# A change to a kernel

A Trainium2 kernel in raw Bass. Each change is traced through the code before it is run; then its result is given, and at the end why.

## The inputs

From the reference program:

~~~python
kernel_name = 'mk_adaln_d1_jaxref_r8_268de6'
~~~

The reference program's inputs, by name, type and shape:

~~~text
L0_attn_x: float32 [4, 512, 128]
L0_attn_norm_w: float32 [128]
L0_attn_in_w: float32 [512, 128]
L0_attn_in_b: float32 [512]
L0_attn_dwa_k: float32 [256, 1, 4]
L0_attn_dwa_b: float32 [256]
L0_attn_A: float32 [256, 16]
L0_attn_Bm: float32 [16, 256]
L0_attn_sym_k: float32 [256, 1, 9]
L0_attn_sym_b: float32 [256]
L0_attn_pw_w: float32 [256, 256]
L0_attn_pw_b: float32 [256]
L0_attn_ha_w: float32 [128, 256]
L0_attn_ha_b: float32 [128]
L0_attn_hb_w: float32 [128, 256]
L0_attn_hb_b: float32 [128]
L0_attn_fuse_w: float32 [256, 256]
L0_attn_fuse_b: float32 [256]
L0_attn_out_w: float32 [128, 256]
L0_attn_out_b: float32 [128]
L0_ffn_router_w: float32 [160, 128]
L0_ffn_expert_bias: float32 [160]
L0_ffn_w_gate: float32 [160, 64, 128]
L0_ffn_w_down: float32 [160, 128, 64]
L0_ffn_w_gate_shared: float32 [64, 128]
L0_ffn_w_down_shared: float32 [128, 64]
L0_c: float32 [4, 128]
L0_wmod: float32 [128, 768]
~~~

## The kernel

This version passes the check below. Parts that the changes do not touch are left out, as marked.

~~~python
from contextlib import ExitStack
import concourse.bass as bass
from concourse import mybir
F32 = mybir.dt.float32
F16 = mybir.dt.float16
I32 = mybir.dt.int32
U32 = mybir.dt.uint32
ALU = mybir.AluOpType
ACT = mybir.ActivationFunctionType
AX = mybir.AxisListType
P = 128
B, L, D = 4, 512, 128
DI = 2 * D
ML = DI // P
DS, DC = 16, 4
KS = 9
PADL = KS // 2
NT = L // P
E, TOPK, INTER = 160, 8, 64
ROUTED_SCALE = 2.5
PAIRS = E // 2
WS = 16.0
ES = 64.0
# ... lines 24 to 26 left out
PLACE = [i for g in GROUPS for i, _ in enumerate(g)]
# ... lines 28 to 40 left out
TBL = [sum(11 if len(g) > 1 else 7 for g in GROUPS[:h]) for h in range(PARTS + 1)]
XRING = 4
GRING = 2
WCOLS = 1024
# ... lines 45 to 52 stand in the diff
V = {}
_at = 0
for _n, _w in (("norm_w", 1), ("in_b", 4), ("dwa_b", ML), ("sym_b", ML), ("pw_b", ML),
               ("ha_b", 1), ("hb_b", 1), ("dwa_k", ML * DC), ("sym_k", ML * KS), ("A", ML * DS), ("BmT", ML * DS),
               ("cT", B), ("jcol", 1), ("phalf", 1), ("iota", E)):
# ... lines 58 to 60 left out
M = {}
# ... lines 62 to 67 left out
C = {}
# ... lines 69 to 73 left out
def walk(setup, att, piece, table, step, comb):
    setup(0)
    att(0, "stat")
# ... lines 77 to 107 stand in the diff
        for i in range(ahead, ahead + n):
            step(0, i)
        ahead += n
    for c in range(B):
        more = c + 1 < B
        now = ((0, 0, 0, 0), (0, 0, 0, 0), (2, 1, 1, 2), (3, 3, 2, 3))[c]
# ... lines 114 to 148 stand in the diff
        early(now[2])
        if more:
            att(c + 1, "ya")
        att(c, "page")
# ... lines 153 to 159 stand in the diff
    att(B - 1, "wk")
    for i in range(ahead, STEPS[0] + 2):
        step(0, i)
    done = 0
    for h in range(1, PARTS):
        at = {1: {10: 1, 15: 2, 20: 3, 24: 4}, 2: {5: 5, 9: 6, 12: 7, 16: 8, 19: 9, 23: 10, 26: 11}}[h]
# ... lines 166 to 172 left out
def build(nc, x, vecs, mats, wmod_d, outT_d, consts, rows, frow_d, symT, rsgT, sdT, idf_c, wg_d, wd_d, out):
    xs = [nc.dram_tensor(f"xs{h}", (XROWS[h], 2 * D), F16, kind="Internal").ap() for h in range(PARTS)]
    ys = [nc.dram_tensor(f"ys{h}", (XROWS[h], D), I32, kind="Internal").ap() for h in range(PARTS)]
    with ExitStack() as ctx:
        def sb(name, shape, dt=F32):
            return ctx.enter_context(nc.sbuf_tensor(name, shape, dt))
        def sem(name):
            return ctx.enter_context(nc.semaphore(name))
        bank = [ctx.enter_context(nc.psum_tensor(f"bank{i}", [P, 512], F32)) for i in range(8)]
        TB, A1, A2, A3, A4, XB, UB, YB = bank
        TBh, XBh = TB[:].bitcast(F16), XB[:].bitcast(F16)
        wg_h, wg_l = sb("wg_h", [P, PAIRS * P], F16), sb("wg_l", [P, PAIRS * P], F16)
        wd = sb("wd", [P, PAIRS * P])
# ... lines 186 to 192 left out
        win_h, win_l = sb("win_h", [P, DI], F16), sb("win_l", [P, DI], F16)
        wc_h, wc_l = sb("wc_h", [P, KS * DI], F16), sb("wc_l", [P, KS * DI], F16)
        wa_h, wa_l = sb("wa_h", [P, DC * DI], F16), sb("wa_l", [P, DC * DI], F16)
        wb = sb("wb", [P, ML, DI])
        wo = [sb(f"wo{i}", [P, ML, D]) for i in range(2)]
# ... lines 198 to 201 left out
        obg, ro_t = sb("obg", [64, D]), sb("ro_t", [64, D], F16)
        tmp_h = sb("tmp_h", [64, 3, DI], F16)
        inb2, nws = sb("inb2", [P, ML]), sb("nws", [P, 1])
        mod = sb("mod", [P, B, 6 * D])
        pool_a = sb("pool_a", [P, 3072])
        winf = pool_a[:, 3072 - 2 * DI:]
        res = sb("res", [P, B * NT, D])
        t1, h = sb("t1", [P, NT, D]), sb("h", [P, NT, D])
# ... lines 210 to 213 left out
        gate = attw[:, 1024:2048].rearrange("p (m l) -> p m l", m=ML)
        symr = attw[:]
        hl = [sb(f"hl{i}", [P, NT, 2 * D], F16) for i in range(2)]
        h2T = sb("h2T", [P, L])
# ... lines 218 to 241 left out
        ones_e, held, fresh, jump = (sb(n, [P, E]) for n in ("ones_e", "held", "fresh", "jump"))
# ... lines 243 to 250 left out
        mat = pool_a
        pool_b = sb("pool_b", [P, 2048])
# ... lines 253 to 263 stand in the diff
        bd_all = pool_d[:, 1024:2048]
        bd = [bd_all[:, 512 * i:512 * (i + 1)].rearrange("p (q s) -> p q s", q=GP) for i in range(2)]
        gmat, qmat = pool_d[:, 0:P], pool_d[:, P:P + DI]
        waf = pool_d[:, 384:640]
        ak, a1, bm4 = (pool_d[:, 640 + i * DI:640 + (i + 1) * DI].rearrange("p (m k) -> p m k", m=ML) for i in range(3))
# ... lines 269 to 275 stand in the diff
        def m(name, i=0, n=None):
            at, w = M[name]
            return mat[:, at + i:at + (w if n is None else i + n)]
        def k(name, rows=P):
            at, w = C[name]
# ... lines 281 to 290 stand in the diff
            "wt_set sd_ps t3_set one_e init_set state "
            "tbl tbl_ps tbl_ps2 tab_set sel_set "
# ... lines 293 to 295 left out
        s |= {f"ld_wg{i}": sem(f"ld_wg{i}") for i in range(PIECES // 2)}
# ... lines 297 to 300 left out
        def over(ap, n):
            return ap.rearrange("p (o e) -> p o e", o=1).broadcast_to([P, n, ap.shape[1]])
# ... lines 303 to 310 left out
        def nothing(*_):
# ... lines 312 to 316 left out
        def _(sp):
# ... lines 318 to 324 left out
            sp.dma_start(symr, symT.broadcast_to([P, KS * DI])).then_inc(s["ld_sym"], 16)
            sp.dma_start(idf[:], idf_c).then_inc(s["ld_idf"], 16)
            sp.dma_start(cst[:], consts).then_inc(s["ld_cst"], 16)
            sp.dma_start(outT[:], outT_d.rearrange("p (m d) -> p m d", m=ML)).then_inc(s["ld_outT"], 16)
            sp.dma_start(brow[:], rows.broadcast_to([P, E + D])).then_inc(s["ld_rows"], 16)
            sp.dma_start(frow, frow_d).then_inc(s["ld_frow"], 16)
            load_chunk(1)
            sp.dma_start(rsg[:], rsgT).then_inc(s["ld_rsg"], 16)
            sp.dma_start(sdf[:], sdT).then_inc(s["ld_sd"], 16)
            load_chunk(2)
            load_chunk(3)
            for i in range(PIECES):
                sp.dma_start(wd[:, i * WCOLS:(i + 1) * WCOLS], wg_d[:, i * WCOLS:(i + 1) * WCOLS]).then_inc(s[f"ld_wg{i // 2}"], 16)
            def clear(h_):
# ... lines 339 to 352 stand in the diff
            clear(2)
            def load(h_, i):
                g = G0[h_] + i
                r = g % XRING
                if g >= XRING:
                    sp.wait_ge(s["tr_ps"], g - XRING + 1)
                sp.dma_start(xg[r], xs[h_][i * SLOTS:(i + 1) * SLOTS].rearrange("(q p) d -> p q d", p=P))\
                    .then_inc(ld_x[r], 16)
            def store(h_, i):
                g = G0[h_] + i
                sp.wait_ge(s["y_set"], g + 1)
                if i >= STATIC:
                    sp.wait_ge(s["y1_set"], O0[h_] + i - STATIC + 1)
# ... lines 366 to 368 left out
            def step(h_, i):
                if i == 0:
                    for c in GROUPS[h_]:
                        sp.wait_ge(s[f"scat{c}"], 16 * NT * TOPK)
                    if h_ == 0:
                        sp.wait_ge(s["wb_set"], 1)
# ... lines 375 to 380 left out
            def comb(n):
                sp.wait_ge(s["ot_set"], n + 1)
                sp.dma_start(ov[n], ot[n % 2][:]).then_inc(s[f"out_st{n % 2}"], 16)
            walk(nothing, nothing, nothing, nothing, step, comb)
            for i in range(2):
                sp.wait_ge(s[f"out_st{i}"], 16 * B * NT // 2)
# ... lines 387 to 399 stand in the diff
                            g.tensor_scalar(ak[:, mm, 32 * q:32 * q + DS], v("A", mm * DS, DS),
                                            v("dwa_k", mm * DC + q), None, ALU.mult)
                            g.tensor_copy(bm4[:, mm, 32 * q:32 * q + DS], v("BmT", mm * DS, DS))
                        for q in (0, 32):
                            g.tensor_scalar(scol[:, mm, q:q + KS], v("sym_k", mm * KS, KS), v("in_b", ML + mm), None,
                                            ALU.mult)
# ... lines 406 to 458 stand in the diff
                    if PLACE[c] == 0:
                        pool.wait_ge(s[f"zeroed{h_}"], 16 * ZEROS[h_])
                    pool.wait_ge(s["hl_lo"], c + 1)
                    for t in (2, 3, 0, 1):
                        if t % 2 == 0:
                            pool.wait_ge(s["idx_set"], 2 * c + 2 - t // 2)
                        for q in range(TOPK):
                            g.indirect_dma_start(xs[h_], bass.IndirectOffsetOnAxis(ap=idx[:, c * NT + t, q:q + 1], axis=0),
                                                 hl[c % 2][:, t, :], None).then_inc(s[f"scat{c}"], 16)
            def comb(n):
# ... lines 469 to 477 left out
                    pool.wait_ge(s["comb_read"], n - GRING + 1)
                for q in range(TOPK):
# ... lines 480 to 486 stand in the diff
            def rows_of(b):
                act.wait_ge(s["mod_ps"], 2 * b + 1)
                a(mod[:, b, 0:512], XB[:], ACT.Copy).then_inc(s["mod_half"], 1)
                act.wait_ge(s["mod_ps"], 2 * b + 2)
                a(mod[:, b, 512:768], UB[:, 0:256], ACT.Copy).then_inc(s["mod_half"], 1)
            def taps_hi(q):
                w = slice(q * KS * DI // SYMQ, (q + 1) * KS * DI // SYMQ)
                act.wait_ge(s["sym_set"], q + 1)
                a(wc_h[:, w], symr[:, w], ACT.Copy).then_inc(s["wc_hi"], 1)
            def setup(n):
                if n == 0:
                    act.wait_ge(s["ld_vec"], 16)
                    a(scb, v("cT", 0, B).rearrange("p (b o) -> p b o", o=1).broadcast_to([P, B, P]), ACT.Silu)\
                        .then_inc(s["scb_set"], 1)
                    rows_of(0)
                elif n == 2:
# ... lines 503 to 510 stand in the diff
                    a(tmp_h[32:64, 0], A3[32:64, 0:DI], ACT.Copy, scale=ES).then_inc(s["sc_hi"], 1)
                    act.wait_ge(s["winf_set"], 2)
                    a(win_h[:], winf[:, 0:DI], ACT.Copy).then_inc(s["win_hi"], 1)
                elif n == 7:
                    act.wait_ge(s["nws_set"], 2)
                    for i, bk in enumerate((XB, UB)):
                        act.wait_ge(s["wk_ps"], i + 1)
                        a(wa_h[:, 512 * i:512 * (i + 1)], bk[:], ACT.Identity, scale=nws[:, 0:1]).then_inc(s["wa_hi"], 1)
                    act.wait_ge(s["rows_ps"], 1)
                    a(rdwa[0:32], YB[0:32, 256:512], ACT.Copy, scale=WS)
                    a(tmp_h[32:64, 1], YB[32:64, 256:512], ACT.Copy, scale=WS).then_inc(s["rows_hi"], 1)
                    act.wait_ge(s["wb_ps"], 1)
                    a(wb[:].rearrange("p m o -> p (m o)"), TB[:], ACT.Copy, scale=WS).then_inc(s["wb_set"], 1)
                elif n == 8:
                    act.wait_ge(s["ld_rows"], 16)
                    a(rrtr[0:32], ebias[0:32], ACT.Copy, scale=ES)
# ... lines 527 to 534 stand in the diff
                    a(wg_h[:, w], wd[:, w], ACT.Copy, scale=ES).then_inc(s["w_hi"], 1)
# ... lines 536 to 550 stand in the diff
                    last.then_inc(s["sq_set"], 1)
                elif n == "rms":
# ... lines 553 to 555 left out
                elif n == "orow":
                    act.wait_ge(s["rout_set"], 3 * c + 1)
                    a(rout[c % 2][0:32], obg[0:32], ACT.Copy, scale=ES)
                    a(ro_t[32:64], obg[32:64], ACT.Copy, scale=ES).then_inc(s["rout_set"], 1)
                elif n == "turn":
                    act.wait_ge(s["pads"], 5)
                    act.wait_ge(s["hnT_ps"], c + 1)
                    if c >= 2:
                        act.wait_ge(s["y_ps"], 2 * (c - 2) + 2)
                    a(hnT[c % 2][:, :, PADL:PADL + L], TBh.rearrange("p (a l) -> p a l", a=2), ACT.Copy)\
                        .then_inc(s["hnT_set"], 1)
                elif n in ("silu0", "silu1"):
# ... lines 568 to 571 left out
                    a(s32[:, q, :], (A1, A2)[q][:], ACT.Silu, scale=1.0 / ES).then_inc(s["s_set"], 1)
                elif n == "gate":
                    if c:
                        act.wait_ge(s["o_ps"], c)
                    for q in range(ML):
                        act.wait_ge(s["gate_ps"], c * ML + q + 1)
                        a(gate[:, q, :], (A3, A4)[q][:], ACT.Tanh, bias=inb2[:, q:q + 1], scale=0.5 / ES)\
                            .then_inc(s["gate_set"], 1)
                elif n == "h2":
                    act.wait_ge(s["nb2_set"], c + 1)
                    act.wait_ge(s["base_set"], min(c + 2, B))
# ... lines 583 to 588 stand in the diff
                    act.wait_ge(s["h2_set"], c * 2 + 2)
                    a(hl[c % 2][:, :, 0:D], h[:], ACT.Copy).then_inc(s["hl_hi"], 1)
                    act.wait_ge(s["h2T_ps"], c + 1)
                    a(h2T[:], TB[:], ACT.Copy).then_inc(s["h2T_set"], 1)
                elif n == "logit":
                    if c >= 2:
                        act.wait_ge(s["wk_set"], (c - 1) * NT * TOPK)
                    for q in range(2):
                        act.wait_ge(s["lg_ps"], 2 * c + q + 1)
                        a(pr[c % 2][:, 2 * q:2 * q + 2, :],
                          (A4, A3)[q][:, 0:2 * E].rearrange("p (n e) -> p n e", n=2),
                          ACT.Sigmoid).then_inc(s["pr_set"], 1)
# ... lines 601 to 604 left out
            def step(h_, i):
# ... lines 606 to 640 left out
        def _(dve):
            e = nc.vector
            def newton(dst, src, eps, n):
                at, w = NEWTON * n, src.shape[1]
# ... lines 645 to 648 left out
                dve.wait_ge(s["newton"], at + 2)
                e.tensor_scalar(dst.bitcast(I32), i_, -1.0, BITS, ALU.mult, ALU.add).then_inc(s["newton"], 1)
                for i in range(3):
                    dve.wait_ge(s["newton"], at + 3 + 3 * i)
                    e.tensor_tensor(q_, dst, dst, ALU.mult).then_inc(s["newton"], 1)
                    dve.wait_ge(s["newton"], at + 4 + 3 * i)
                    e.scalar_tensor_tensor(out=q_, in0=q_, scalar=-0.5, in1=v_, op0=ALU.mult, op1=ALU.mult)\
                        .then_inc(s["newton"], 1)
                    dve.wait_ge(s["newton"], at + 5 + 3 * i)
                    e.scalar_tensor_tensor(out=dst, in0=q_, scalar=1.5, in1=dst, op0=ALU.add, op1=ALU.mult)\
                        .then_inc(s["newton"], 1)
                dve.wait_ge(s["newton"], at + NEWTON)
            def mod_of(b):
# ... lines 662 to 714 stand in the diff
                        e.scalar_tensor_tensor(out=wa_l[:, 512 * i:512 * (i + 1)], in0=bk[:], scalar=nws[:, 0:1],
                                               in1=wa_h[:, 512 * i:512 * (i + 1)], op0=ALU.mult, op1=ALU.subtract)\
                            .then_inc(s["wa_lo"], 1)
                    dve.wait_ge(s["rows_hi"], 1)
                    e.scalar_tensor_tensor(out=rdwa[32:64], in0=YB[32:64, 256:512], scalar=WS, in1=tmp_h[32:64, 1],
                                           op0=ALU.mult, op1=ALU.subtract).then_inc(s["rows_lo"], 1)
                elif n == 8:
                    dve.wait_ge(s["ld_cst"], 16)
                    e.tensor_scalar(hc[0][:], v("iota", 0, E), float(T0), float(T0), ALU.mult, ALU.add)
                    e.memset(run[0][:, 0:1], float(E))
                    e.tensor_copy(thr1[:], k("thr")).then_inc(s["init_set"], 1)
                    dve.wait_ge(s["rr_set"], 1)
# ... lines 727 to 737 stand in the diff
                if n == "stat":
                    all_ = range(c, B if c else 1)
                    w = slice(c * NT, (all_[-1] + 1) * NT)
# ... lines 741 to 749 left out
                    dve.wait_ge(s["aggr"], c + 1)
                    newton(rstd[:, w], mv[:, w, 1], 1e-5, nth(c, "rstd"))
# ... lines 752 to 758 stand in the diff
                        dve.wait_ge(s["base_set"], c)
                    e.tensor_tensor(h[:], t1[:], modr(c, 1), ALU.mult).then_inc(s["h_set"], 1)
                    dve.wait_ge(s["h_set"], c + 1)
                    e.tensor_tensor(h[:], h[:], modr(c, 0), ALU.add).then_inc(s["hn_set"], 1)
                elif n == "base":
                    dve.wait_ge(s["hn_set"], c + 1)
                    e.tensor_tensor(t1[:], h[:], modr(c, 2), ALU.mult).then_inc(s["u_set"], 1)
                    dve.wait_ge(s["u_set"], c + 1)
                    e.tensor_tensor(xc, t1[:], xc, ALU.add).then_inc(s["base_set"], 1)
# ... lines 768 to 778 stand in the diff
                    e.scalar_tensor_tensor(out=wo[c % 2][:], in0=outT[:], scalar=0.5 / WS, in1=modr(c, 2, ML),
                                           op0=ALU.mult, op1=ALU.mult).then_inc(s["wo_set"], 1)
                    dve.wait_ge(s["ld_sd"], 16)
# ... lines 782 to 792 stand in the diff
                elif n == "yb":
                    for q in range(ML):
                        dve.wait_ge(s["gate_set"], c * ML + q + 1)
                        dve.wait_ge(s["y_ps"], c * ML + q + 1)
                        e.scalar_tensor_tensor(out=gate[:, q, :], in0=gate[:, q, :], scalar=1.0, in1=(A1, A2)[q][:],
                                               op0=ALU.add, op1=ALU.mult).then_inc(s["gy_set"], 1)
                elif n == "h2":
                    dve.wait_ge(s["o_ps"], c + 1)
                    dve.wait_ge(s["base_set"], c + 1)
                    e.tensor_tensor(xc, A3[:].rearrange("p (n d) -> p n d", d=D), xc, ALU.add).then_inc(s["x2_set"], 1)
# ... lines 803 to 825 left out
                elif n == "wk":
# ... lines 827 to 838 left out
                    e.tensor_scalar(sme[:], sm[b][:], 1e-9, 1.0 / ROUTED_SCALE, ALU.add, ALU.mult).then_inc(s["rs_set"], 1)
                    dve.wait_ge(s["rs_set"], 2 * c + 1)
                    e.reciprocal(rs[:], sme[:]).then_inc(s["rs_set"], 1)
                    dve.wait_ge(s["rs_set"], 2 * c + 2)
                    dve.wait_ge(s["wk_set"], (c + 1) * NT * TOPK)
                    e.tensor_tensor(wt[:, tiles, :], wk[:], bc(rs[:], TOPK), ALU.mult).then_inc(s["wt_set"], 1)
                elif n == "mask":
                    b = c % 2
                    for t in range(NT):
                        dve.wait_ge(s["pr_set"], 2 * c + t // 2 + 1)
                        e.max(mx[:, t, :], pr[b][:, t, :]).then_inc(s["mx_set"], 1)
                    for t in range(NT):
                        dve.wait_ge(s["mx_set"], c * NT + t + 1)
# ... lines 852 to 855 left out
                elif n == "page":
                    b, i = c % 2, PLACE[c]
                    at = sum((6, 8)[j] for j in PLACE[:c])
# ... lines 859 to 921 left out
            def table(h_, stage):
# ... lines 923 to 926 left out
                    e.tensor_scalar(sel[h_][:], TB[:, OPAGES[h_]:2 * OPAGES[h_]], v("phalf"), None, ALU.is_equal)\
                        .then_inc(s["sel_set"], 1)
                    return
                at = TBL[h_]
# ... lines 931 to 954 left out
            def step(h_, i):
# ... lines 956 to 971 left out
            def comb(n):
                y = yg[n % GRING]
                at = 3 * n
                dve.wait_ge(s[f"gath{n % GRING}"], 16 * TOPK * (n // GRING + 1))
                dve.wait_ge(s["wt_set"], n // NT + 1)
                e.tensor_tensor(y, y, bc(wt[:, n, :], D), ALU.mult).then_inc(s["yw"], 1)
                dve.wait_ge(s["yw"], at + 1)
                e.tensor_tensor(y[:, 0:4], y[:, 0:4], y[:, 4:8], ALU.add).then_inc(s["yw"], 1)
                dve.wait_ge(s["yw"], at + 2)
                e.tensor_tensor(y[:, 0:2], y[:, 0:2], y[:, 2:4], ALU.add).then_inc(s["yw"], 1)
                dve.wait_ge(s["yw"], at + 3)
                e.tensor_tensor(zo[:], y[:, 0], y[:, 1], ALU.add).then_inc(s["comb_read"], 1)
                dve.wait_ge(s["comb_read"], n + 1)
                e.tensor_tensor(zo[:], zo[:], row(n // NT, 5), ALU.mult).then_inc(s["z_set"], 1)
                dve.wait_ge(s["z_set"], n + 1)
                if n >= 2:
# ... lines 988 to 994 stand in the diff
            turn = nc.tensor.transpose
            def split(dst, lhs, rhs, start=True, stop=True):
# ... lines 997 to 1000 left out
            def rows_of(b):
                if b:
                    pe.wait_ge(s["mod_half"], 2 * b)
                mm(XB[:], scb[:, b, :], wmod[:, 0:512]).then_inc(s["mod_ps"], 1)
                mm(UB[:, 0:256], scb[:, b, :], wmod[:, 512:768]).then_inc(s["mod_ps"], 1)
            def setup(n):
                if n == 0:
                    pe.wait_ge(s["ld_wmod"], 16)
# ... lines 1009 to 1037 left out
                elif n == 7:
# ... lines 1039 to 1041 left out
                    for q in range(DC):
                        last = mm((XB, UB)[q // 2][:, q % 2 * DI:(q % 2 + 1) * DI], wzT[:, q, :], waf)
                        if q % 2:
                            last.then_inc(s["wk_ps"], 1)
                    pe.wait_ge(s["cols_set"], 1)
                    pe.wait_ge(s["one_set"], 2)
                    pe.wait_ge(s["ld_frow"], 16)
                    mm(YB[0:64, 256:512], bzc, waf, start=True, stop=False)
                    mm(YB[0:64, 256:512], byc, m("fuseT", 0, DI), start=False, stop=False)
                    mm(YB[0:64, 256:512], jbc, m("fuseT", DI, DI), start=False, stop=False)
                    mm(YB[0:64, 256:512], one64, frow, start=False, stop=True).then_inc(s["rows_ps"], 1)
                    pe.wait_ge(s["hnT_set"], 1)
                    for q in range(ML):
                        last = mm(TB[:, q * DI:(q + 1) * DI], qmat[:, q * P:(q + 1) * P], m("fuseT", DI, DI))
                    last.then_inc(s["wb_ps"], 1)
# ... lines 1057 to 1062 stand in the diff
                    if ready and i % (KS // SYMQ) == 0:
                        pe.wait_ge(s["wc_lo"], i // (KS // SYMQ) + 1)
                    w = slice(i * DI + q * P, i * DI + (q + 1) * P)
                    split(bk[:], (w_h[:, w], w_l[:, w]),
                          (hn[:, 0, i + k0:i + k0 + L], hn[:, 1, i + k0:i + k0 + L]),
                          start=start and i == i0, stop=False)
            def att(c, n):
                hn = hnT[c % 2]
                if n == "turn":
                    pe.wait_ge(s["ld_cst"], 16)
                    pe.wait_ge(s["hr_lo"], c + 1)
                    if c == 1:
                        pe.wait_ge(s["wb_set"], 1)
# ... lines 1076 to 1082 left out
                    last.then_inc(s["hnT_ps"], 1)
                elif n in ("conv0a", "conv1a"):
                    q = int(n[4])
# ... lines 1086 to 1096 stand in the diff
                elif n == "gate":
                    if c:
                        pe.wait_ge(s["rank_read"], 2 * c)
                    else:
                        pe.wait_ge(s["win_lo"], 1)
                        pe.wait_ge(s["cols_set"], 1)
                    for q in range(ML):
                        w = slice(q * P, (q + 1) * P)
                        split((A3, A4)[q][:], (win_h[:, w], win_l[:, w]),
                              (hn[:, 0, PADL:PADL + L], hn[:, 1, PADL:PADL + L])).then_inc(s["gate_ps"], 1)
                elif n == "ya":
                    if c == 0:
                        pe.wait_ge(s["wa_lo"], 2)
                        pe.wait_ge(s["rows_lo"], 1)
# ... lines 1111 to 1181 left out
            def table(h_, stage):
# ... lines 1183 to 1189 left out
            at = {}
            def step(h_, i):
# ... lines 1192 to 1204 left out
                if 1 <= i <= STEPS[h_]:
# ... lines 1206 to 1208 left out
                    pe.wait_ge(s["xT_set"], g + 1)
                    if g:
# ... lines 1211 to 1218 stand in the diff
                            last = split(UB[:, c_], (wg_h[:, w], wg_l[:, w]), (x_[:, 0, c_], x_[:, 1, c_]))
                    else:
# ... lines 1221 to 1223 left out
                        _, at[g] = nc.values_load_multi_w_load_instructions(
# ... lines 1225 to 1259 left out
def kernel(**inputs):
# ... lines 1261 to 1292 left out
    wd = f["w_down"].reshape(PAIRS, 2, D, INTER).transpose(1, 3, 0, 2).reshape(P, PAIRS * D)
# ... lines 1294 to 1306 left out
~~~

## The check

Each version is built for the chip and then run in the instruction-level simulator with its race detector on. The run must end, and the outputs must be finite and agree with the reference within bounds. A version can fail by a data race, a semaphore race, a deadlock, NaN or inf, wrong values, a read of memory that it has not written, or a refusal by the build. The simulator fills memory that was never written with NaN and refuses most reads of bytes that still belong to an earlier tile.

## Change 1, to the kernel above

~~~diff
--- before.py
+++ after.py
@@ -45,8 +45,8 @@
 PIECES = PAIRS * P // WCOLS
 ZCOLS = 4096
 ZEROS = [n * 2 * D // P // ZCOLS for n in XROWS]
-ONPOOL = 6
 SYMQ = 3
+SPLIT = (6, 3)
 NEWTON = 12
 MAGIC = float(3 * 2 ** 22)
 BITS = 1597463007.0
@@ -77,31 +77,35 @@
     setup(1)
     att(0, "norm")
     setup(2)
-    att(0, "base")
+    att(0, "square")
     setup(3)
     att(0, "rms")
     setup(4)
+    att(0, "low")
     att(0, "turn")
     setup(5)
-    piece(0, 2)
     att(0, "conv0a")
+    setup(6)
     att(0, "conv0b")
-    setup(6)
     att(0, "silu0")
+    att(0, "wo")
     att(0, "conv1a")
+    att(0, "conv1b")
     setup(7)
+    att(0, "silu1")
+    att(0, "gate")
     att(0, "orow")
-    att(0, "conv1b")
-    att(0, "silu1")
-    piece(2, 4)
-    att(0, "gate")
+    att(0, "base")
     att(1, "stat")
+    piece(0, 4, 0, 0)
     att(1, "norm")
-    att(1, "base")
+    piece(0, 0, 0, 1)
     att(0, "ya")
     setup(8)
+    att(1, "square")
     att(1, "rms")
-    piece(4, 6)
+    att(1, "low")
+    piece(4, 6, 1, 1)
     ahead = 0
     def early(n):
         nonlocal ahead
@@ -114,35 +118,44 @@
         front = more and c > 0
         if front:
             att(c + 1, "norm")
+            att(c + 1, "square")
             att(c + 1, "base")
         att(c, "yb")
         if front:
             att(c + 1, "rms")
+            att(c + 1, "low")
+        elif more:
+            att(c + 1, "base")
         att(c, "o")
         if c and c - 1 in ENDS:
             table(ENDS.index(c - 1), 1)
         if more:
             att(c + 1, "turn")
-            att(c + 1, "orow")
-        if c == 0:
-            setup(9)
-            piece(6, 10)
+        if c == 1:
+            piece(0, 0, 6, 7)
         early(now[0])
         att(c, "h2")
         if more:
             att(c + 1, "conv0a")
         early(now[1])
+        if c == 0:
+            setup(9)
+        att(c, "sign")
         att(c, "turn2")
         att(c, "logit")
         if more:
             att(c + 1, "conv0b")
         if c:
             att(c - 1, "wk")
+            if more:
+                att(c + 1, "conv1a")
         else:
             setup(10)
         att(c, "mask")
+        if c == 0:
+            piece(6, 10, 1, 2)
+            att(c + 1, "conv1a")
         if more:
-            att(c + 1, "conv1a")
             att(c + 1, "conv1b")
             att(c + 1, "silu0")
             att(c + 1, "silu1")
@@ -153,7 +166,15 @@
         early(now[3])
         if more:
             att(c + 1, "gate")
+            att(c + 1, "wo")
         att(c, "weigh")
+        if more:
+            att(c + 1, "orow")
+        if c == 0:
+            setup(11)
+            piece(0, 0, 2, 6)
+        elif c == 1:
+            piece(0, 0, 7, 10)
         if c in ENDS:
             table(ENDS.index(c), 0)
     table(PARTS - 1, 1)
@@ -253,11 +274,11 @@
         ysb = [pool_b[:, 1024 * i:1024 * (i + 1)].rearrange("p (q d) -> p q d", d=D) for i in range(2)]
         wmod = pool_b[:, 0:6 * D]
         frow = pool_b[0:1, 6 * D:1024]
-        gmag, gsgn = ([pool_b[:, 1024 + (2 * j + i) * DI:1024 + (2 * j + i + 1) * DI].rearrange("p (k d) -> p k d", k=2)
-                       for j in range(2)] for i in range(2))
+        gmag, gsgn = (pool_b[:, 1024 + i * DI:1024 + (i + 1) * DI].rearrange("p (k d) -> p k d", k=2) for i in range(2))
         pool_c = sb("pool_c", [P, 2048])
         yg = [pool_c[:, 1024 * i:1024 * (i + 1)].rearrange("p (k d) -> p k d", k=TOPK) for i in range(GRING)]
         zero = pool_c[:].bitcast(F16)
+        dum = sb("dum", [P, 1])
         zo, ot = sb("zo", [P, D]), [sb(f"ot{i}", [P, D]) for i in range(2)]
         pool_d = sb("pool_d", [P, 2048])
         go = [pool_d[:, 512 * i:512 * (i + 1)] for i in range(2)]
@@ -269,7 +290,7 @@
         bzc, byc, jbc = (pool_d[:, 1408 + 64 * i:1472 + 64 * i] for i in range(3))
         scol = pool_d[:, 1600:1728].rearrange("p (m k) -> p m k", m=ML)
         one64, jb = pool_d[0:1, 1728:1792], pool_d[:, 1792:1793]
-        wzT = t1
+        wzT = h2T[:].rearrange("p (q d) -> p q d", q=DC)
         def v(name, i=0, n=1):
             at = V[name][0] + i
             return vec[:, at:at + n]
@@ -281,10 +302,10 @@
             return cst[0:rows, at:at + w]
         ebias, outb = brow[0:64, 0:E], brow[0:64, E:E + D]
         s = {n: sem(n) for n in (
-            "ld_vec ld_wmod ld_mat ld_outT ld_cst ld_rows ld_frow ld_sym ld_rsg ld_sd ld_idf ld_wd w_hi w_lo w_es w_dve x_in0 x_in1 x_in2 x_in3 "
+            "ld_vec ld_wmod ld_mat ld_outT ld_cst ld_rows ld_frow ld_sym ld_rsg ld_sd ld_idf ld_wd w_hi w_lo pool_zero x_in0 x_in1 x_in2 x_in3 "
             "zeroed0 zeroed1 zeroed2 zset pads wz_zero one_set bd_zero scb_set mod_ps mod_half mod_set wo_set "
             "ak_set fold1 fold1_sb jb_set fold2 fold2_sb fold3 fold3_sb cols_set wk_ps rout_set wa_hi wa_lo rows_ps rows_hi rows_lo "
-            "wb_ps wb_set sc_ps sc_hi sc_lo nws_set winf_set win_hi win_lo sym_set wc_hi wc_lo rr_set "
+            "wb_ps wb_set sc_ps sc_hi sc_lo nws_set winf_set win_hi win_lo sym_set wc_hi wc_lo rr_set table_set "
             "stats aggr nb_set t1_set newton h_set hn_set sq_set u_set base_set sdg_set hr_hi hr_lo hnT_ps hnT_set conv_ps s_set gate_ps gate_set "
             "y_ps gy_set o_ps x2_set stats2 aggr2 nb2_set t2_set hm_set h2_set hl_hi hl_lo h2T_ps h2T_set lg_ps pr_set sh_ps ss_set "
             "mx_set rp_set mask_set rk_ps rank_read pg past_set kx_set idx_set wk_set sm_set rs_set "
@@ -339,14 +360,10 @@
                 of = xs[h_].rearrange("(p r) d -> p (r d)", p=P)
                 for q in range(ZEROS[h_]):
                     sp.dma_start(of[:, q * ZCOLS:(q + 1) * ZCOLS], zero).then_inc(s[f"zeroed{h_}"], 16)
+            sp.wait_ge(s["zset"], 1)
+            clear(0)
             for i in range(PIECES):
-                if i < ONPOOL:
-                    sp.wait_ge(s["w_lo"], i + 1)
-                else:
-                    sp.wait_ge(s["w_dve"], i + 1 - ONPOOL)
-                if i == 0:
-                    sp.wait_ge(s["zset"], 1)
-                    clear(0)
+                sp.wait_ge(s["w_lo"], i + 1)
                 sp.dma_start(wd[:, i * WCOLS:(i + 1) * WCOLS], wd_d[:, i * WCOLS:(i + 1) * WCOLS]).then_inc(s["ld_wd"], 16)
                 if i == 5:
                     clear(1)
@@ -387,13 +404,15 @@
         @block.gpsimd
         def _(pool):
             g = nc.gpsimd
-            g.memset(pool_d[:, 640:1793], 0.0).then_inc(s["pads"], 1)
             for i in range(2):
                 g.memset(hnT[i][:, :, 0:PADL], 0.0).then_inc(s["pads"], 1)
                 g.memset(hnT[i][:, :, PADL + L:], 0.0).then_inc(s["pads"], 1)
             def setup(n):
                 if n == 0:
-                    pool.wait_ge(s["pads"], 1)
+                    g.memset(ones_e[:], 1.0).then_inc(s["one_e"], 1)
+                    pool.wait_ge(s["pool_zero"], 1)
+                    for i in (4, 36):
+                        g.memset(one64[:, i:i + 1], 1.0).then_inc(s["one_set"], 1)
                     pool.wait_ge(s["ld_vec"], 16)
                     for mm in range(ML):
                         for q in range(DC):
@@ -406,53 +425,6 @@
                             g.tensor_copy(scol[:, mm, q + KS:q + KS + 1], v("sym_b", mm))
                         last = g.tensor_copy(a1[:, mm, 32:32 + DS], v("A", mm * DS, DS))
                     last.then_inc(s["ak_set"], 1)
-                elif n == 3:
-                    pool.wait_ge(s["ld_mat"], 16)
-                    g.tensor_scalar(winf[:, DI:], m("in_wT", DI, DI), v("norm_w"), ES, ALU.mult, ALU.mult)\
-                        .then_inc(s["winf_set"], 1)
-                    g.tensor_scalar(winf[:, 0:DI], m("in_wT", 0, DI), v("norm_w"), ES, ALU.mult, ALU.mult)\
-                        .then_inc(s["winf_set"], 1)
-                    pool.wait_ge(s["ld_sym"], 16)
-                    pool.wait_ge(s["winf_set"], 2)
-                    for q in range(SYMQ):
-                        w = symr[:, q * KS * DI // SYMQ:(q + 1) * KS * DI // SYMQ].rearrange("p (t o) -> p t o", o=DI)
-                        g.tensor_tensor(w, w, over(winf[:, DI:], KS // SYMQ), ALU.mult).then_inc(s["sym_set"], 1)
-                    for i in (4, 36):
-                        g.memset(one64[:, i:i + 1], 1.0).then_inc(s["one_set"], 1)
-                    g.memset(zero, 0.0).then_inc(s["zset"], 1)
-                    g.memset(ones_e[:], 1.0).then_inc(s["one_e"], 1)
-                elif n == 4:
-                    mod_of(1)
-                elif n == 7:
-                    pool.wait_ge(s["wa_lo"], 2)
-                    pool.wait_ge(s["rows_lo"], 1)
-                    pool.wait_ge(s["wb_set"], 1)
-                    g.memset(bd_all, 0.0).then_inc(s["bd_zero"], 1)
-                elif n == 9:
-                    mod_of(2)
-                    mod_of(3)
-            def mod_of(b):
-                pool.wait_ge(s["mod_half"], 2 * b + 2)
-                gv = mod[:, b].rearrange("p (q j d) -> p q j d", q=2, j=3)
-                at = 5 + 6 * (b - 1)
-                pool.wait_ge(s["mod_set"], at)
-                g.tensor_scalar(gv[:, :, 1, :], gv[:, :, 1, :], 1.0, None, ALU.add).then_inc(s["mod_set"], 1)
-                g.tensor_scalar(gsgn[1], gv[:, :, 2, :], 0.0, 2.0, ALU.is_ge, ALU.mult).then_inc(s["mod_set"], 1)
-                pool.wait_ge(s["mod_set"], at + 2)
-                g.tensor_scalar(gsgn[1], gsgn[1], -1.0, None, ALU.add).then_inc(s["mod_set"], 1)
-                pool.wait_ge(s["mod_set"], at + 3)
-                g.tensor_tensor(gmag[1], gsgn[1], gv[:, :, 2, :], ALU.mult).then_inc(s["mod_set"], 1)
-                pool.wait_ge(s["mod_set"], at + 4)
-                g.tensor_scalar(gmag[1], gmag[1], 0.25, None, ALU.max).then_inc(s["mod_set"], 1)
-                pool.wait_ge(s["mod_set"], at + 5)
-                g.tensor_tensor(gv[:, :, 2, :], gsgn[1], gmag[1], ALU.mult).then_inc(s["mod_set"], 1)
-            def piece(i0, i1):
-                for i in range(i0, min(i1, ONPOOL)):
-                    w = slice(i * WCOLS, (i + 1) * WCOLS)
-                    pool.wait_ge(s["w_hi"], i + 1)
-                    g.tensor_scalar(wd[:, w], wd[:, w], ES, None, ALU.mult).then_inc(s["w_es"], 1)
-                    pool.wait_ge(s["w_es"], i + 1)
-                    g.tensor_tensor(wg_l[:, w], wd[:, w], wg_h[:, w], ALU.subtract).then_inc(s["w_lo"], 1)
             def att(c, n):
                 if n == "page":
                     h_ = PART[c]
@@ -480,7 +452,7 @@
                     g.indirect_dma_start(yg[n % GRING][:, q, :].bitcast(I32), None, ys[h_],
                                          bass.IndirectOffsetOnAxis(ap=idx[:, n, q:q + 1], axis=0))\
                         .then_inc(s[f"gath{n % GRING}"], 16)
-            walk(setup, att, piece, nothing, nothing, comb)
+            walk(setup, att, nothing, nothing, nothing, comb)
         @block.scalar
         def _(act):
             a = nc.scalar.activation
@@ -503,8 +475,8 @@
                     rows_of(1)
                 elif n == 4:
                     taps_hi(0)
+                    taps_hi(1)
                 elif n == 5:
-                    taps_hi(1)
                     taps_hi(2)
                     act.wait_ge(s["sc_ps"], 1)
                     a(rsym[0:32], A3[0:32, 0:DI], ACT.Copy, scale=ES)
@@ -527,8 +499,9 @@
                     a(tmp_h[32:64, 2, 0:E], ebias[32:64], ACT.Copy, scale=ES).then_inc(s["rr_set"], 1)
                 elif n == 9:
                     rows_of(2)
+                elif n == 10:
                     rows_of(3)
-            def piece(i0, i1):
+            def piece(i0, i1, *_):
                 for i in range(i0, i1):
                     w = slice(i * WCOLS, (i + 1) * WCOLS)
                     act.wait_ge(s[f"ld_wg{i // 2}"], 32)
@@ -536,15 +509,14 @@
             def att(c, n):
                 if n == "norm":
                     act.wait_ge(s["nb_set"], 1 + (c > 0))
-                    if c == 1:
-                        act.wait_ge(s["wk_ps"], 2)
-                    elif c:
+                    act.wait_ge(s["base_set"], c)
+                    if c >= 2:
                         act.wait_ge(s["kx_set"], 2 * (c - 1))
                     for t in range(NT):
                         w = slice(c * NT + t, c * NT + t + 1)
                         last = a(t1[:, t, :], res[:, c * NT + t, :], ACT.Identity, bias=nb[:, w], scale=rstd[:, w])
                     last.then_inc(s["t1_set"], 1)
-                elif n == "base":
+                elif n == "square":
                     act.wait_ge(s["hn_set"], c + 1)
                     for t in range(NT):
                         last = a(hr_h[:, t, :], h[:, t, :], ACT.Square, scale=D ** -0.5, accum_out=ms[:, t:t + 1])
@@ -583,6 +555,8 @@
                     for t in range(NT):
                         a(t1[:, t, :], res[:, c * NT + t, :], ACT.Identity, bias=nb2[:, t:t + 1],
                           scale=rstd2[:, t:t + 1]).then_inc(s["t2_set"], 1)
+                elif n == "sign":
+                    a(dum[:], v("phalf"), ACT.Sigmoid).then_inc(s["table_set"], 1)
                 elif n == "turn2":
                     if c >= 2:
                         act.wait_ge(s[f"scat{c - 2}"], 16 * NT * TOPK)
@@ -662,53 +636,75 @@
                 dve.wait_ge(s["mod_half"], 2 * b + 2)
                 gv = mod[:, b].rearrange("p (q j d) -> p q j d", q=2, j=3)
                 e.tensor_scalar(gv[:, :, 1, :], gv[:, :, 1, :], 1.0, None, ALU.add).then_inc(s["mod_set"], 1)
-                e.tensor_scalar(gsgn[0], gv[:, :, 2, :], 0.0, 2.0, ALU.is_ge, ALU.mult).then_inc(s["mod_set"], 1)
-                dve.wait_ge(s["mod_set"], 2)
-                e.scalar_tensor_tensor(out=gmag[0], in0=gsgn[0], scalar=-1.0, in1=gv[:, :, 2, :], op0=ALU.add, op1=ALU.mult)\
+                e.tensor_scalar(gsgn, gv[:, :, 2, :], 0.0, 2.0, ALU.is_ge, ALU.mult).then_inc(s["mod_set"], 1)
+                dve.wait_ge(s["mod_set"], 5 * b + 2)
+                e.scalar_tensor_tensor(out=gmag, in0=gsgn, scalar=-1.0, in1=gv[:, :, 2, :], op0=ALU.add, op1=ALU.mult)\
                     .then_inc(s["mod_set"], 1)
-                dve.wait_ge(s["mod_set"], 3)
-                e.tensor_scalar(gmag[0], gmag[0], 0.25, None, ALU.max).then_inc(s["mod_set"], 1)
-                dve.wait_ge(s["mod_set"], 4)
-                e.scalar_tensor_tensor(out=gv[:, :, 2, :], in0=gsgn[0], scalar=-1.0, in1=gmag[0], op0=ALU.add, op1=ALU.mult)\
+                dve.wait_ge(s["mod_set"], 5 * b + 3)
+                e.tensor_scalar(gmag, gmag, 0.25, None, ALU.max).then_inc(s["mod_set"], 1)
+                dve.wait_ge(s["mod_set"], 5 * b + 4)
+                e.scalar_tensor_tensor(out=gv[:, :, 2, :], in0=gsgn, scalar=-1.0, in1=gmag, op0=ALU.add, op1=ALU.mult)\
                     .then_inc(s["mod_set"], 1)
+            def taps(q):
+                return slice(q * KS * DI // SYMQ, (q + 1) * KS * DI // SYMQ)
+            def sym(q):
+                w = symr[:, taps(q)].rearrange("p (t o) -> p t o", o=DI)
+                e.tensor_tensor(w, w, over(winf[:, DI:], KS // SYMQ), ALU.mult).then_inc(s["sym_set"], 1)
+            def taps_lo(q):
+                dve.wait_ge(s["wc_hi"], q + 1)
+                e.tensor_tensor(wc_l[:, taps(q)], symr[:, taps(q)], wc_h[:, taps(q)], ALU.subtract).then_inc(s["wc_lo"], 1)
+            e.memset(pool_d[:, 640:1793], 0.0).then_inc(s["pool_zero"], 1)
+            e.memset(pool_c[:], 0.0).then_inc(s["zset"], 1)
             def setup(n):
                 if n == 1:
                     dve.wait_ge(s["ld_vec"], 16)
                     mod_of(0)
                     e.tensor_scalar(nws[:], v("norm_w"), WS, None, ALU.mult).then_inc(s["nws_set"], 1)
                     e.tensor_scalar(inb2[:], v("in_b", 0, ML), 0.5, None, ALU.mult).then_inc(s["nws_set"], 1)
+                elif n == 2:
+                    dve.wait_ge(s["ld_mat"], 16)
+                    e.tensor_scalar(winf[:, DI:], m("in_wT", DI, DI), v("norm_w"), ES, ALU.mult, ALU.mult)\
+                        .then_inc(s["winf_set"], 1)
+                    e.tensor_scalar(winf[:, 0:DI], m("in_wT", 0, DI), v("norm_w"), ES, ALU.mult, ALU.mult)\
+                        .then_inc(s["winf_set"], 1)
+                elif n == 3:
+                    dve.wait_ge(s["ld_sym"], 16)
+                    dve.wait_ge(s["winf_set"], 1)
+                    sym(0)
+                elif n == 4:
+                    sym(1)
                 elif n == 5:
+                    sym(2)
+                    taps_lo(0)
                     dve.wait_ge(s["fold1"], 1)
                     e.tensor_copy(gmat, YB[:, 0:P])
                     e.tensor_copy(qmat, YB[:, P:P + DI]).then_inc(s["fold1_sb"], 1)
                     e.tensor_tensor(jb, YB[:, 384:385], v("hb_b"), ALU.add).then_inc(s["jb_set"], 1)
-                    for q in range(SYMQ):
-                        w = slice(q * KS * DI // SYMQ, (q + 1) * KS * DI // SYMQ)
-                        dve.wait_ge(s["wc_hi"], q + 1)
-                        e.tensor_tensor(wc_l[:, w], symr[:, w], wc_h[:, w], ALU.subtract).then_inc(s["wc_lo"], 1)
+                    taps_lo(1)
                     dve.wait_ge(s["sc_hi"], 1)
                     e.scalar_tensor_tensor(out=rsym[32:64], in0=A3[32:64, 0:DI], scalar=ES, in1=tmp_h[32:64, 0],
                                            op0=ALU.mult, op1=ALU.subtract).then_inc(s["sc_lo"], 1)
-                    dve.wait_ge(s["win_hi"], 1)
-                    e.tensor_tensor(win_l[:], winf[:, 0:DI], win_h[:], ALU.subtract).then_inc(s["win_lo"], 1)
+                    taps_lo(2)
                     dve.wait_ge(s["fold2"], 1)
-                    dve.wait_ge(s["base_set"], 1)
                     e.memset(wzT[:], 0.0).then_inc(s["wz_zero"], 1)
+                    dve.wait_ge(s["jb_set"], 1)
+                    for q in (4, 36):
+                        e.tensor_copy(byc[:, q:q + 1], v("ha_b"))
+                        e.tensor_copy(jbc[:, q:q + 1], jb)
+                    for q in range(DC):
+                        e.tensor_copy(bzc[32 * q:32 * q + 32, q:q + 1], A4[32 * q:32 * q + 32, P:P + 1])
+                        last = e.tensor_copy(bzc[32 * q:32 * q + 32, 32 + q:33 + q], A4[32 * q:32 * q + 32, P:P + 1])
+                    last.then_inc(s["cols_set"], 1)
                     dve.wait_ge(s["wz_zero"], 1)
                     for q in range(DC):
                         last = e.tensor_copy(wzT[32 * q:32 * q + 32, q, :], A4[32 * q:32 * q + 32, 0:P])
                     last.then_inc(s["fold2_sb"], 1)
-                    for q in range(DC):
-                        e.tensor_copy(bzc[32 * q:32 * q + 32, q:q + 1], A4[32 * q:32 * q + 32, P:P + 1])
-                        e.tensor_copy(bzc[32 * q:32 * q + 32, 32 + q:33 + q], A4[32 * q:32 * q + 32, P:P + 1])
-                    dve.wait_ge(s["jb_set"], 1)
-                    for q in (4, 36):
-                        e.tensor_copy(byc[:, q:q + 1], v("ha_b"))
-                        last = e.tensor_copy(jbc[:, q:q + 1], jb)
-                    last.then_inc(s["cols_set"], 1)
                 elif n == 6:
                     dve.wait_ge(s["fold3"], 1)
                     e.tensor_copy(waf, YB[:, 0:DI]).then_inc(s["fold3_sb"], 1)
+                    dve.wait_ge(s["win_hi"], 1)
+                    e.tensor_tensor(win_l[:], winf[:, 0:DI], win_h[:], ALU.subtract).then_inc(s["win_lo"], 1)
+                    mod_of(1)
                 elif n == 7:
                     for i, bk in enumerate((XB, UB)):
                         dve.wait_ge(s["wa_hi"], i + 1)
@@ -727,11 +723,19 @@
                     e.scalar_tensor_tensor(out=rrtr[32:64], in0=ebias[32:64], scalar=ES, in1=tmp_h[32:64, 2, 0:E],
                                            op0=ALU.mult, op1=ALU.subtract).then_inc(s["rr_set"], 1)
                 elif n == 10:
-                    for i in range(ONPOOL, PIECES):
-                        w = slice(i * WCOLS, (i + 1) * WCOLS)
-                        dve.wait_ge(s["w_hi"], i + 1)
-                        e.scalar_tensor_tensor(out=wg_l[:, w], in0=wd[:, w], scalar=ES, in1=wg_h[:, w], op0=ALU.mult,
-                                               op1=ALU.subtract).then_inc(s["w_dve"], 1)
+                    mod_of(2)
+                    dve.wait_ge(s["wa_lo"], 2)
+                    dve.wait_ge(s["rows_lo"], 1)
+                    dve.wait_ge(s["wb_set"], 1)
+                    e.memset(bd_all, 0.0).then_inc(s["bd_zero"], 1)
+                elif n == 11:
+                    mod_of(3)
+            def piece(h0, h1, i0, i1):
+                for i in range(i0, i1):
+                    w = slice(i * WCOLS, (i + 1) * WCOLS)
+                    dve.wait_ge(s["w_hi"], i + 1)
+                    e.scalar_tensor_tensor(out=wg_l[:, w], in0=wd[:, w], scalar=ES, in1=wg_h[:, w], op0=ALU.mult,
+                                           op1=ALU.subtract).then_inc(s["w_lo"], 1)
             def att(c, n):
                 tiles = slice(c * NT, c * NT + NT)
                 xc = res[:, tiles, :]
@@ -752,7 +756,7 @@
                     e.scalar_tensor_tensor(out=nb[:, w], in0=mv[:, w, 0], scalar=-1.0, in1=rstd[:, w], op0=ALU.mult,
                                            op1=ALU.mult).then_inc(s["nb_set"], 1)
                 elif n == "norm":
-                    dve.wait_ge(s["mod_set"], 5 + 6 * c)
+                    dve.wait_ge(s["mod_set"], 5 * (c + 1))
                     dve.wait_ge(s["t1_set"], c + 1)
                     if c:
                         dve.wait_ge(s["hr_lo"], c)
@@ -768,11 +772,13 @@
                 elif n == "rms":
                     dve.wait_ge(s["sq_set"], c + 1)
                     newton(rms[:], ms[:], 1e-6, nth(c, "rms"))
+                elif n == "low":
                     for t in range(NT):
                         dve.wait_ge(s["hr_hi"], c * NT + t + 1)
                         last = e.scalar_tensor_tensor(out=hr_l[:, t, :], in0=h[:, t, :], scalar=rms[:, t:t + 1],
                                                       in1=hr_h[:, t, :], op0=ALU.mult, op1=ALU.subtract)
                     last.then_inc(s["hr_lo"], 1)
+                elif n == "wo":
                     dve.wait_ge(s["ld_outT"], 16)
                     if c >= 2:
                         dve.wait_ge(s["o_ps"], c - 1)
@@ -782,11 +788,9 @@
                     if c >= 2:
                         dve.wait_ge(s["sd_ps"], c - 1)
                     e.tensor_tensor(sdg[c % 2][:], sdf[:], mod[0:INTER, c, 5 * D:], ALU.mult).then_inc(s["sdg_set"], 1)
+                    dve.wait_ge(s["ld_rows"], 16)
+                    e.tensor_tensor(obg[:], outb, mod[0:64, c, 2 * D:3 * D], ALU.mult).then_inc(s["rout_set"], 1)
                 elif n == "orow":
-                    dve.wait_ge(s["ld_rows"], 16)
-                    if c >= 2:
-                        dve.wait_ge(s["o_ps"], c - 1)
-                    e.tensor_tensor(obg[:], outb, mod[0:64, c, 2 * D:3 * D], ALU.mult).then_inc(s["rout_set"], 1)
                     dve.wait_ge(s["rout_set"], 3 * c + 2)
                     e.scalar_tensor_tensor(out=rout[c % 2][32:64], in0=obg[32:64], scalar=ES, in1=ro_t[32:64], op0=ALU.mult,
                                            op1=ALU.subtract).then_inc(s["rout_set"], 1)
@@ -988,7 +992,7 @@
                     dve.wait_ge(s[f"out_st{n % 2}"], 16 * (n // 2))
                 dve.wait_ge(s["t3_set"], n // NT + 1)
                 e.tensor_tensor(ot[n % 2][:], zo[:], res[:, n, :], ALU.add).then_inc(s["ot_set"], 1)
-            walk(setup, att, nothing, table, step, comb)
+            walk(setup, att, piece, table, step, comb)
         @block.tensor
         def _(pe):
             mm = nc.tensor.matmul
@@ -1057,6 +1061,7 @@
                 elif n == 9:
                     pe.wait_ge(s["wa_lo"], 2)
                     rows_of(2)
+                elif n == 10:
                     rows_of(3)
             def taps(q, hn, k0, i0, i1, w_h, w_l, bk, start, ready):
                 for i in range(i0, i1):
@@ -1086,11 +1091,11 @@
                     pe.wait_ge(s["hnT_set"], c + 1)
                     if c:
                         pe.wait_ge(s["gy_set"], 2 * (c - 1) + q + 1)
-                    taps(q, hn, 0, 0, 5, wc_h, wc_l, (A1, A2)[q], True, c + q == 0)
+                    taps(q, hn, 0, 0, SPLIT[q], wc_h, wc_l, (A1, A2)[q], True, c + q == 0)
                 elif n in ("conv0b", "conv1b"):
                     q = int(n[4])
                     bk = (A1, A2)[q]
-                    taps(q, hn, 0, 5, KS, wc_h, wc_l, bk, False, c + q == 0)
+                    taps(q, hn, 0, SPLIT[q], KS, wc_h, wc_l, bk, False, c + q == 0)
                     if c + q == 0:
                         pe.wait_ge(s["sc_lo"], 1)
                     mm(bk[:], rsym[:, q * P:(q + 1) * P], k("isym", 64), start=False, stop=True).then_inc(s["conv_ps"], 1)
@@ -1211,8 +1216,7 @@
                         pe.wait_ge(s["g_set"], g)
                     else:
                         pe.wait_ge(s["mod_half"], 2 * B)
-                        pe.wait_ge(s["w_lo"], ONPOOL)
-                        pe.wait_ge(s["w_dve"], PIECES - ONPOOL)
+                        pe.wait_ge(s["w_lo"], PIECES)
                     if n < STATIC:
                         for q in range(GP):
                             w, c_ = slice((n * GP + q) * P, (n * GP + q + 1) * P), slice(q * P, (q + 1) * P)
~~~

### Trace

1. The hunks in order.
   - Constants: `ONPOOL` goes and `SPLIT = (6, 3)` arrives.
   - `walk`: "base" is split into "square" and "base". "low", "wo", "sign" and `setup(11)` are new. `piece` takes four arguments.
   - Buffers: `gmag` and `gsgn` become single views of `pool_b`. `dum` [P,1] is new. `wzT` moves from `t1` to `h2T`.
   - Semaphores: `w_es` and `w_dve` go; `pool_zero` and `table_set` arrive.
   - SP: `clear(0)` runs ahead of the weight loop, and every piece waits on `w_lo`.
   - Pool: the `pool_d` memset, its setups 3, 4, 7 and 9, `mod_of` and `piece` go.
   - ACT: `taps_hi(1)` moves to setup 4 and `rows_of(3)` to setup 10. "norm" waits on `base_set`, "base" is renamed "square", and "sign" is added.
   - DVE: receives the two memsets, `winf`, `sym`, all four `mod_of`, `bd_all` and all pieces. "low", "wo" and "orow" are re-cut.
   - PE: `rows_of(3)` moves, the conv loops use `SPLIT`, and the expert step waits `w_lo` at `PIECES`.

2. `gmag, gsgn`: the old expression gave `gmag[0]` columns 1024 to 1279 and `gsgn[0]` columns 1280 to 1535 (j = 0, i = 0 and 1). The new one gives the same two ranges. `wmod` holds columns 0 to 767 and `frow` row 0 of columns 768 to 1023, so there is no overlap. The size [P, 2, 128] matches `gv[:, :, 2, :]`. Closed.

3. `mod_set` counts: each `mod_of(b)` increments five times. For b = 0 the waits are 2, 3, 4. For b = 1 they are 7, 8, 9, starting from 5; for b = 3 they are 17, 18, 19, starting from 15. "norm" waits `5 * (c + 1)`, which is 5 for c = 0 and 20 for c = 3. All writers are now on DVE, and the calls come at setups 1, 6, 10 and 11. The counts agree.

4. The `pool_d` memset changes engine and semaphore. Old: `g.memset(pool_d[:, 640:1793], 0.0).then_inc(s["pads"], 1)`. New: `e.memset(pool_d[:, 640:1793], 0.0).then_inc(s["pool_zero"], 1)` on DVE. Do the readers and later writers still wait? Pool setup 0 has `pool.wait_ge(s["pool_zero"], 1)` before the `one64`, `ak`, `a1`, `bm4` and `scol` writes. The matching replacement of `pool.wait_ge(s["pads"], 1)` is present, so those writes are ordered after the zeroing.

5. The same move takes one increment off `pads`. What remains on Pool is
   `for i in range(2):` with
   `g.memset(hnT[i][:, :, 0:PADL], 0.0).then_inc(s["pads"], 1)` and
   `g.memset(hnT[i][:, :, PADL + L:], 0.0).then_inc(s["pads"], 1)`.
   Trip i = 0 brings `pads` to 2; trip i = 1 brings it to 4. The earlier total was 1 + 4 = 5.

6. Who waits on `pads`? ACT `att(c, "turn")` begins `act.wait_ge(s["pads"], 5)`. Was it altered? The ACT hunks around it are `@@ -536,15 +509,14 @@` and `@@ -583,6 +555,8 @@`. The offset after the first is 28 lines, and 583 − 555 is also 28, so nothing between them changed. "turn" lies between them and keeps the value 5.

7. Could another increment supply the fifth? The printed lines hold none. The old printed increments add up to exactly 5, the very value the passing wait asks for. A sixth in a left-out line would have let that wait pass before one of the pad memsets. The diff adds no `pads` increment: the new DVE memsets raise `pool_zero`, `zset` and `bd_zero`. So `pads` stops at 4 and the wait for 5 is never met.

8. Does execution reach that wait? The new `walk` for ACT is: setup 0, "stat", `setup(1)`, "norm", setup 2, "square", setup 3, "rms", setup 4, "low", "turn".
   - "norm" needs `nb_set` 1 from DVE "stat". `base_set` at least 0 holds at once.
   - "square" needs `hn_set` 1, which DVE "norm" gives after `mod_set` 5 and `t1_set` 1.
   - Setup 4 runs `taps_hi(0)` and `taps_hi(1)`, which need `sym_set` 1 and 2. DVE `sym(0)` and `sym(1)` stand in setups 3 and 4, after `winf_set` 1 and `ld_sym`.
   
   No printed wait here depends on a later ACT step. ACT therefore reaches "turn" with c = 0 and stops.

9. Who depends on ACT passing "turn"? `hnT_set` comes only after it. PE conv0a has `pe.wait_ge(s["hnT_set"], c + 1)`, so PE stops in "conv0a". DVE setup 5 runs `sym(2)`, `taps_lo(0)`, the `fold1` copies and `taps_lo(1)`, then stops at `dve.wait_ge(s["sc_hi"], 1)`, since ACT setup 5 stands behind "turn". SP stops at `w_lo` 1, because `piece` on DVE lies far behind. Nothing can release the chain.

10. Could a race appear before the stop? Among the places reached are these.
    - `sym(0)` to `sym(2)` rewrite thirds of `symr` in place. `taps_hi(q)` waits `sym_set` q + 1 and reads the third with the same index. `taps_lo(q)` waits `wc_hi` q + 1, which follows that read and implies DVE's write of the third has landed.
    - `winf[:, DI:]` is written first and `winf_set` 1 is waited before `sym(0)`. ScalarE and VectorE are strict FIFO by the Trainium skill's tensor engine page, and the vector page warns that its pipeline flush does not make a same-engine read-after-write safe; the explicit wait covers that.
    - `clear(0)` reads `zero`, that is all of `pool_c`, after `zset` 1, and DVE's memset covers all 2048 columns.
    - The `gmat` and `qmat` copies land in `pool_d` columns 0 to 383, outside the zeroed 640 to 1792.
    - "low" reads `rms` after `newton` ends with a wait, and reads `hr_h` after `hr_hi` for each tile.
    
    None of these printed places shows an unordered pair.

11. Build rules for the new operands: DVE memsets of SBUF fp32, a `tensor_tensor` of `symr` with a broadcast view, and an ACT Sigmoid from `v("phalf")` to `dum` are all SBUF operands that the Trainium skill allows on those engines. `dum` holds only 4 bytes per partition. No refusal is visible.

12. Later places, never reached. `SPLIT` gives q = 0 trips 0 to 5 then 6 to 8, and q = 1 trips 0 to 2 then 3 to 8, so nine taps each. The pieces are 0, 1, 2 to 5, 6, 7 to 9, in ascending order, ten in all, against `PIECES` = 80 · 128 / 1024 = 10. Both counts close. The `bd_all` zeroing and the `h2T` reuse are not settled here, since they sit past the stop.

13. Weighing: the lost `pads` increment is certain on every schedule and stands in the first attention block, before any other doubtful access. The forecast is a hang: ACT waits for `pads` 5 with 4 available, and PE, DVE, SP and Pool wait behind it.

Verdict before the run: it deadlocks (chance of passing: 2 in 100).

### Result

The version deadlocked.

~~~text
DeadlockException: Deadlock detected!
simulate(): machine quiescent with 17 timeline(s) still parked — deadlock:
  core 0 I-1432: parked on SemWait { wait: SyncWait { sync_type: semaphore, id: 123, ant_name: Some("pads"), wait_mode: sem_ge_imm, wait_value: Some(5), wait_reg: None }, receive_overhead_ns: 4 }
  core 0 I-2541: parked on SemWait { wait: SyncWait { sync_type: semaphore, id: 151, ant_name: Some("sc_hi"), wait_mode: sem_ge_imm, wait_value: Some(1), wait_reg: None }, receive_overhead_ns: 7 }
  core 0 I-4232: parked on SemWait { wait: SyncWait { sync_type: semaphore, id: 176, ant_name: Some("hnT_set"), wait_mode: sem_ge_imm, wait_value: Some(1), wait_reg: None }, receive_overhead_ns: 12 }
[cut]
~~~

## Trying a fix

Steps 5 to 7 found it: I-1432 is ACT "turn", parked on `pads` at 5 while four increments remain. The parked `sc_hi` and `hnT_set` waits are step 9's chain. The repair must ask for the four `hnT` pad memsets; `pool_zero` already covers the moved one.

~~~diff
--- before.py
+++ after.py
@@ -531,5 +531,5 @@
                     a(ro_t[32:64], obg[32:64], ACT.Copy, scale=ES).then_inc(s["rout_set"], 1)
                 elif n == "turn":
-                    act.wait_ge(s["pads"], 5)
+                    act.wait_ge(s["pads"], 4)
                     act.wait_ge(s["hnT_ps"], c + 1)
                     if c >= 2:
~~~

With four increments left, a wait for 4 still covers every pad memset and can be met, so "turn" raises `hnT_set` and frees the chain. The patch adds no access and no count. The risk is a second fault past the old stop: the `h2T` reuse, the later `rows_of(3)`, or a left-out line. The printed counts of `w_lo`, `rout_set`, `mod_set` and `base_set` close, which favours a pass. Chance of passing: 86 in 100.

The patched version failed with a data race.

~~~text
RaceCondition: Single-core race (core 0)
WRITE(key0) without proper synchronization with prior op READ(key0) which is PE instruction #194, but this WRITE is only synchronized with PE instructions through #181.
Prior Instruction I-4440 :  PE Matmult out=[dt.float32@bank6_set:[[512, 128], [1, 256]]] in=[dt.float32@pool_b_set+512:[[2048, 128], [1, 256]], dt.float32@key0_set+384:[[640, 128], [1, 128]]] start_tensor_calc=True stop_tensor_calc=True tile_size=(128, 128) tile_position=(0, 0)  update:S[mod_ps]++1
Current Instruction I-2782 : DVE MatchReplace wait:S[mx_set]>=3 out=[dt.float32@key0_set+320:[[640, 128], [1, 160]]] in=[dt.float32@mx_set+16:[[32, 128], [1, 8]], dt.float32@pr0_set+320:[[640, 128], [1, 160]]] imm_value=2.0 
~~~

### A second try, on top of the first

The first fault is gone: "turn" passed, and a race it hid shows. PE #194 is the `UB` matmul of `rows_of(3)`: `key0` columns 384 to 511 match `scb[:, 3]`, so `scb` likely lies over `key0`. I-2782, a DVE match-replace waiting for `mx_set` 3, is likely tile 2 of "mask", c = 0; it writes columns 320 to 479. Before the change, PE and ACT ran `rows_of(3)` in setup 9, ACT piece 6 followed, and DVE setup 10 waited for `w_hi` 7, which covered that read. The change moved `rows_of(3)` to setup 10 and the DVE pieces past "mask"; `mod_of(2)` waits only for `mod_half` 6. DVE has to see `mod_ps` at 8, four batches of two, before "mask". A wait ending setup 10 does that for tiles 2 and 3 and keeps the new order.

~~~diff
--- before.py
+++ after.py
@@ -729,4 +729,5 @@
                     dve.wait_ge(s["wb_set"], 1)
                     e.memset(bd_all, 0.0).then_inc(s["bd_zero"], 1)
+                    dve.wait_ge(s["mod_ps"], 2 * B)
                 elif n == 11:
                     mod_of(3)
~~~

The eighth `mod_ps` increment sits on the very matmul the message names, so the DVE writes follow it. PE `rows_of(3)` needs `mod_half` 6, which ACT gives in setup 9, and no printed line before it waits for DVE setup 10, so no cycle appears. What remains is another order that the old `w_hi` wait or the Pool work carried, in left-out lines of the mask, page or step parts. Chance of passing: 77 in 100.

The patched version passed the check.

The run confirms that "turn" passes at four increments and that no race or stall remains in the simulator; the patched version was not run on a chip. The patch cures both faults. Ending setup 10 with the wait also holds the `mx` searches and tiles 0 and 1 of "mask", which gives up their overlap with `rows_of(3)`. Placing `scb` over `key0` and taking I-2782 for tile 2 of "mask" were guesses at left-out lines; the column offsets 3 · 128 = 384 and 2 · 160 = 320 in the message fit them.

## Why change 1 failed

First fault: a wait for 5 cannot pass when only 4 increments exist, a rule that comes from the code. Before the change the `pool_d` memset on Pool gave the fifth. A chip would hang too (not run): the Trainium skill's page on debugging hangs lists unsatisfiable semaphore waits as a cause.

Second fault: where two buffers share bytes and different engines use them, a write into the later one must be ordered after the last read, through the earlier one, of the bytes that it overwrites, by a wait or a chain of waits. DVE and PE are unsynchronized engines, so their places in `walk` order nothing between them. Before the change ACT linked them: its `rows_of(3)` waited for `mod_ps` 8, its piece 6 then raised `w_hi` to 7, and DVE waited for that before "mask". That link ran through a weight piece, so it left when the pieces and `rows_of(3)` were reordered.

The trace in hindsight. The forecast was right and by the right cause for the run it judged; behind the stall lay a second fault.

Step 1 is false where DVE "receives" "all four `mod_of`" and "all pieces": `mod_of(0)` and pieces 6 to 9 were already there, so three and six moved. It does record that `rows_of(3)` moves on ACT and PE, but no later step asks which order the old setup 10 wait on `w_hi` had carried.

Step 7 is false where it says that a sixth increment would have let the wait for 5 pass before one of the pad memsets: one ordered after that wait, or after the five that it counts, would have been safe. The passing total therefore does not rule out a hidden increment; the message settles that none arrived. Step 8 passed ACT "rms", whose lines are left out; the parked wait confirms it.

Step 12 left `bd_all` and `h2T` open. The patched version ran past both and the check found nothing there. Its list of later places lacked the one that raced, the writes of "mask".

To carry over. When an instruction moves to another engine and raises a new semaphore, recount the old semaphore's remaining increments and compare them with every wait still on it, not only with the waits the diff rewrites. When work with a wait in it moves later, ask also what else that wait had ordered.
